# A change to a kernel

A Trainium2 kernel in Tile for eight cores. Each change is traced through the code before it is run; then its result is given, and at the end why.

## The reference

~~~python
import numpy as np
import jax
import jax.numpy as jnp
def _softmax(x, axis=-1):
    return jax.nn.softmax(x, axis=axis)
def _gelu(x):
    return jax.nn.gelu(x, approximate=True)
def _silu(x):
    return jax.nn.silu(x)
def _sigmoid(x):
    return jax.nn.sigmoid(x)
def _layernorm(x, axis=-1, eps=1e-05):
    m = jnp.mean(x, axis=axis, keepdims=True)
    v = jnp.var(x, axis=axis, keepdims=True)
    return (x - m) / jnp.sqrt(v + eps)
def _scatter_add(tgt, idx, src, axis=0):
    return tgt.at[idx].add(src)
def _segment_sum(src, seg, n):
    return jax.ops.segment_sum(src, seg, n)
kernel_name = 'mk_rec_standalone_d1_rec_r8_a2f685'
def setup_float32(seed: int=0):
    np.random.seed(seed)
    _w = jnp.asarray
    def _rec_inputs():
        import jax
        import jax.numpy as jnp
        _rk = jax.random.key(0)
        r_entity_idxs = jax.random.bernoulli(jax.random.fold_in(_rk, 1), 0.5, (1024, 12500)).astype(jnp.float32)
        return r_entity_idxs
    r_entity_idxs = _rec_inputs()
    def _L0_rec_setup():
        import jax, jax.numpy as jnp
        import numpy as np
        BATCH = 256
        N_ENTITIES = 12500
        LATENT = 128
        key = jax.random.key(0)
        k1, k2 = jax.random.split(key)
        entity_idxs = jax.random.randint(k1, (BATCH, N_ENTITIES), 0, 2).astype(jnp.float32)
        W = jax.random.normal(k2, (LATENT, N_ENTITIES), dtype=jnp.float32) * (1.0 / np.sqrt(N_ENTITIES))
        return {'entity_idxs': entity_idxs, 'W': W}
    _L0_rec_all = _L0_rec_setup()
    _L0_rec_in = {k: v for k, v in _L0_rec_all.items() if k in ('W',)}
    del _L0_rec_all
    return {'r_entity_idxs': r_entity_idxs, 'L0_rec_W': _L0_rec_in['W']}
def reference_float32(r_entity_idxs, L0_rec_W):
    import jax
    import jax.numpy as jnp
    def _L0_rec_ref(entity_idxs, W):
        import jax, jax.numpy as jnp
        import numpy as np
        BATCH = 256
        N_ENTITIES = 12500
        LATENT = 128
        entities = jnp.einsum('be,le->bl', entity_idxs, W)
        s = jnp.sum(entity_idxs, axis=1)
        s_safe = jnp.where(s != 0, s, 1.0)
        scale = jnp.where(s != 0, 1.0 / s_safe, 1.0)
        return entities * scale[:, None]
    y = _L0_rec_ref(r_entity_idxs, L0_rec_W)
    return y
_drawn_inputs = setup_float32
def setup_float32(seed=0):
    import zlib
    import numpy as np
    out = dict(_drawn_inputs(seed))
    spreads = {}
    factors = {}
    for name, (base, spread) in spreads.items():
        noise = np.random.default_rng([zlib.crc32(name.encode()), seed]).standard_normal(out[name].shape)
        drawn = base * np.exp(spread * noise) if base else spread * noise
        out[name] = jnp.asarray(drawn.astype(out[name].dtype))
    for name, factor in factors.items():
        out[name] = (out[name] * factor).astype(out[name].dtype)
    return out
def setup_inputs():
    return {k: jnp.asarray(v).astype(jnp.bfloat16) for k, v in setup_float32(0).items()}
def reference(**inputs):
    out = reference_float32(**{k: v.astype(jnp.float32) for k, v in inputs.items()})
    return jax.tree.map(lambda v: v.astype(jnp.bfloat16), out)
~~~

## The kernel

This version passes the check below.

~~~python
import concourse.bass as bass
from concourse import mybir
from concourse.libnrt import ArmIdentity
from concourse.masks import make_identity
from concourse.replica_groups import get_dma_mask_from_physical
BF = mybir.dt.bfloat16
F32 = mybir.dt.float32
U32 = mybir.dt.uint32
ALU = mybir.AluOpType
P = 128
E = 12500
CE = 1536
G = CE // 4
NB = 8
CB = G // 64
REM0 = 8 * CE
REM = E - REM0
LOADS = [(0, 8), (8, 8), (16, 8), (24, 6), (30, 2)]
R1 = 5
R2 = NB - R1
GROUPS = [list(range(8))]
PE_, ACT_, POOL_, SP_, DVE_ = (
    mybir.EngineType.PE,
    mybir.EngineType.Activation,
    mybir.EngineType.Pool,
    mybir.EngineType.SP,
    mybir.EngineType.DVE,
)
def input_shard_spec():
    return {}
def kernel(tc, ins, outs):
    nc = tc.nc
    x, w, out = ins["r_entity_idxs"], ins["L0_rec_W"], outs[0]
    phys_of = {a.logical: a.pa for a in (ArmIdentity(k, n=128) for k in range(128))}
    def mask(src, dst):
        return get_dma_mask_from_physical(phys_of[src].phys, phys_of[dst].phys)
    def arrivals(dst):
        base = dst - dst % 8
        return sum(
            mask(s, dst).bit_count() for s in range(base, base + 8) if s != dst
        )
    with (
        tc.tile_pool(name="sb", bufs=1) as sb,
        tc.tile_pool(name="ps", bufs=1, space=bass.MemoryType.PSUM) as ps,
        tc.manual_schedule(engines={PE_, ACT_, DVE_, POOL_, SP_}),
    ):
        ident = sb.tile([P, P], BF, name="ident")
        junk = sb.tile([P, 512], BF, name="junk")
        wst = sb.tile([P, 4, G], BF, name="wst")
        wtr = sb.tile([P, CB, P], U32, name="wtr")
        wt1 = sb.tile([P, CB, 2, 129], BF, name="wt1")
        xst = [sb.tile([P, n, G], BF, name=f"xst{h0}") for h0, n in LOADS]
        def pieces(k):
            for t, (h0, n) in zip(xst, LOADS):
                a, b = max(h0, 4 * k), min(h0 + n, 4 * k + 4)
                if a < b:
                    yield t, a - h0, a - 4 * k, b - a
        xtr = [sb.tile([P, CB, P], U32, name=f"xtr{k}") for k in range(NB)]
        xl = sb.tile([P, 256], BF, name="xl")
        wl = sb.tile([P, 256], BF, name="wl")
        xlt = sb.tile([P, 2, P], BF, name="xlt")
        wlt = sb.tile([P, 2, 129], BF, name="wlt")
        part = [sb.tile([P, 130], BF, name=f"part{k}") for k in range(R1)]
        recv1 = sb.tile([P, 9, 130], BF, name="recv1")
        recv2 = sb.tile([P, R2, 9, 130], BF, name="recv2")
        ygat = sb.tile([P, R1, P], BF, name="ygat")
        y1 = sb.tile([P, P], BF, name="y1")
        y2 = sb.tile([P, R2, P], BF, name="y2")
        small = sb.tile([P, R2 + 1, 4], F32, name="small")
        part += [recv2[:, k, 7, :] for k in range(R2)]
        nc.vector.memset(junk[:].bitcast(F32), 0.0)
        nc.vector.memset(recv1[:].bitcast(F32), 0.0)
        nc.vector.memset(recv2[:].bitcast(F32), 0.0)
        nc.vector.memset(ygat[:].bitcast(F32), 0.0)
        for arm in tc.SwitchCoreId([SP_], n=128):
            r = arm.logical % 8
            c0 = r * CE
            lb = (r - 1) % 8
            def load(dst, src, rows, gs=range(4)):
                for g in gs:
                    nc.sync.dma_start(
                        out=dst[32 * g : 32 * g + 32, :, :],
                        in_=src[rows, c0 + g * G : c0 + (g + 1) * G].rearrange(
                            "(h i) e -> i h e", i=32
                        ),
                    )
            for j, (h0, n) in enumerate(LOADS):
                rows = slice(32 * h0, 32 * (h0 + n))
                if j == 0:
                    load(xst[j][:], x, rows, [0, 1])
                    load(wst[:], w, slice(0, P))
                    load(xst[j][:], x, rows, [2, 3])
                else:
                    load(xst[j][:], x, rows)
                if j == 1:
                    nc.sync.dma_start(out=xl[:], in_=x[lb * P : (lb + 1) * P, E - 256 : E])
                    nc.sync.dma_start(out=wl[:], in_=w[:, E - 256 : E])
        make_identity(nc, ident[:])
        nc.gpsimd.memset(wt1[:, :, :, 128:129], 1.0)
        nc.gpsimd.memset(wlt[:, :, 128:129], 1.0)
        warm = ps.tile([P, 512], F32, name="warm")
        def idle(n):
            for _ in range(n):
                nc.tensor.matmul(
                    warm[:], lhsT=junk[:, 0:128], rhs=junk[:], start=True, stop=True
                )
        idle(12)
        def turn(dst, src, c0, c1):
            nc.vector.transpose(
                out=dst[:, c0:c1, :].rearrange("p c (h i) -> p h c i", i=32),
                in_=src.bitcast(U32)[:, :, 32 * c0 : 32 * c1],
            )
        for c in range(0, CB, 2):
            turn(wtr[:], wst[:], c, c + 2)
            nc.scalar.copy(
                out=wt1[:, c : c + 2, :, 0:128].rearrange("p c t l -> p c l t"),
                in_=wtr[:, c : c + 2, :].bitcast(BF).rearrange("p c (l t) -> p c l t", t=2),
            )
        def evac(dst, acc):
            nc.scalar.copy(out=dst[:, 0:128], in_=acc[:, 0:128])
            nc.scalar.copy(out=dst.bitcast(F32)[:, 64:65], in_=acc[:, 128:129])
        def stage(k, acc, step):
            ps_ = list(pieces(k))
            for n, (t, a, b, m) in enumerate(ps_):
                st = step if n == len(ps_) - 1 else CB
                for c0 in range(0, CB, st):
                    turn(
                        xtr[k][:, :, 32 * b : 32 * (b + m)], t[:, a : a + m, :], c0, c0 + st
                    )
            xb = xtr[k][:].bitcast(BF).rearrange("p c (b t) -> p c t b", t=2)
            for c in range(CB):
                for t in range(2):
                    nc.tensor.matmul(
                        acc[:, 0:129],
                        lhsT=xb[:, c, t, :],
                        rhs=wt1[:, c, t, :],
                        start=(c == 0 and t == 0),
                        stop=(c == CB - 1 and t == 1),
                    )
            evac(part[k][:] if k < R1 else part[k], acc)
        def left():
            tp = ps.tile([P, 4, P], BF, name="tp")
            sizes = [128, REM - 128]
            o = 256 - REM
            for q, sz in enumerate(sizes):
                nc.tensor.transpose(tp[0:sz, q, :], xl[:, o + q * P : o + q * P + sz], ident[:])
                nc.tensor.transpose(
                    tp[0:sz, 2 + q, :], wl[:, o + q * P : o + q * P + sz], ident[:]
                )
            for q, sz in enumerate(sizes):
                nc.scalar.copy(out=xlt[0:sz, q, :], in_=tp[0:sz, q, :])
                nc.scalar.copy(out=wlt[0:sz, q, 0:128], in_=tp[0:sz, 2 + q, :])
            al = ps.tile([P, 512], F32, name="accl", tag="acc", bufs=2)
            for q, sz in enumerate(sizes):
                nc.tensor.matmul(
                    al[:, 0:129],
                    lhsT=xlt[0:sz, q, :],
                    rhs=wlt[0:sz, q, :],
                    start=q == 0,
                    stop=q == 1,
                )
            evac(recv1[:, 8, :], al)
            evac(recv2[:, R2 - 1, 8, :], al)
        def fold(acc, srcs, fresh):
            for j, s in enumerate(srcs):
                nc.tensor.matmul(
                    acc[:, 0:128],
                    lhsT=ident[:],
                    rhs=s,
                    start=fresh and j == 0,
                    stop=j == len(srcs) - 1,
                    skip_group_check=not fresh,
                )
        def divisor(sm, got):
            nc.vector.reduce_sum(
                out=sm[:, 0:1],
                in_=got.bitcast(F32)[:, :, 64:65].rearrange("p r o -> p (r o)"),
                axis=mybir.AxisListType.X,
            )
            nc.vector.scalar_tensor_tensor(
                out=sm[:, 1:2],
                in0=sm[:, 0:1],
                scalar=0.0,
                in1=sm[:, 0:1],
                op0=ALU.is_equal,
                op1=ALU.add,
            )
            nc.vector.reciprocal(out=sm[:, 2:3], in_=sm[:, 1:2])
        with tc.collective(
            replica_groups=GROUPS, shared_outs=[recv1[:], recv2[:], ygat[:]], sems=R2 + 3
        ) as cc:
            s1, s3, own, *s2 = cc.sems
            sent = [0] * 8
            def push(me, to, dst, src, sem):
                pa = phys_of[to]
                m = mask(me, to)
                sent[me % 8] += m.bit_count()
                cc.remote_dma(
                    dst,
                    src,
                    remote_sem=sem,
                    local_sem=own,
                    dma_engine_mask=m,
                    pid=pa.pnc,
                    routing_id=pa.rid,
                )
            acc = [
                ps.tile([P, 512], F32, name=f"acc{k}", tag="acc", bufs=2)
                if k < R1
                else ps.tile([P, 512], F32, name=f"acc{k}")
                for k in range(NB)
            ]
            for k in range(NB - 1):
                stage(k, acc[k], CB if k else 2)
                if k == 1:
                    left()
                idle(1)
            for arm in tc.SwitchCoreId([POOL_], n=128):
                me, r = arm.logical, arm.logical % 8
                sent[r] = 0
                for k in range(R1):
                    if r == k + 1:
                        nc.gpsimd.tensor_copy(recv1[:, r, :], part[k][:])
                    else:
                        push(me, me - r + k + 1, recv1[:, r, :], part[k][:], s1)
                if 1 <= r <= R1:
                    cc.wait_inc(s1, arrivals(me), acquire=[recv1[:, 0:8, :]])
            accr = ps.tile([P, 512], F32, name="accr")
            fold(accr, [recv1[:, j, 0:128] for j in (8, *range(8))], True)
            stage(NB - 1, acc[NB - 1], 2)
            divisor(small[:, R2, :], recv1[:])
            nc.scalar.mul(y1[:], accr[:, 0:128], small[:, R2, 2:3])
            for arm in tc.SwitchCoreId([POOL_], n=128):
                me, r = arm.logical, arm.logical % 8
                base = me - r
                for k in range(R2):
                    if r:
                        push(me, base, recv2[:, k, r - 1, :], part[R1 + k], s2[k])
                        if r == R1 + 1 + k:
                            push(me, base, recv2[:, k, 8, :], recv1[:, 8, :], s2[k])
                if 1 <= r <= R1:
                    push(me, base, ygat[:, r - 1, :], y1[:], s3)
                if not r:
                    for k in range(R2):
                        extra = R1 + 1 + k
                        n = arrivals(me)
                        if extra < 8:
                            n += mask(base + extra, me).bit_count()
                        cc.wait_inc(s2[k], n, acquire=[recv2[:, k, 0:7, :]] + ([recv2[:, k, 8, :]] if extra < 8 else []))
                    cc.wait_inc(
                        s3,
                        sum(mask(base + q, me).bit_count() for q in range(1, R1 + 1)),
                        acquire=[ygat[:]],
                    )
                cc.wait_inc(own, sent[r], block_collective=True)
            for k in range(R2):
                fold(acc[R1 + k], [recv2[:, k, j, 0:128] for j in (8, *range(7))], False)
                divisor(small[:, k, :], recv2[:, k, :, :])
                nc.scalar.mul(y2[:, k, :], acc[R1 + k][:, 0:128], small[:, k, 2:3])
        nc.sync.dma_start(
            out=out[0 : R1 * P, :].rearrange("(k p) l -> p k l", p=P), in_=ygat[:]
        )
        for k in range(R2):
            eng = nc.scalar if k % 2 else nc.sync
            eng.dma_start(out=out[(R1 + k) * P : (R1 + k + 1) * P, :], in_=y2[:, k, :])
~~~

## The check

Each version is built for the chip and then run in the instruction-level simulator with its race detector on. The run must end, and the outputs must be finite and agree with the reference within bounds. A version can fail by a data race, a semaphore race, a deadlock, NaN or inf, wrong values, a read of memory that it has not written, or a refusal by the build. The simulator fills memory that was never written with NaN and refuses most reads of bytes that still belong to an earlier tile. Tile gives a tile its slot at its first write; tiles of one tag take their slots in the order in which the code first writes them, while other ready work may be reordered; a deadlock over slots is found when the kernel is built. The race detector takes semaphore waits and drains, with what follows from them, as order. Queue order serves between TensorE's matmuls and transposes, except in the row-tile case below; on another engine it does not order a compute instruction's write after an earlier compute instruction's read, whatever the distance. It also counts as data races, when nothing orders them, two engines on one PSUM bank and 32-partition quadrant, reads included; two matmuls from different row tiles of one tiling mode into one bank and quadrant; and two Pool instructions in which different Q7 cores both read or both write the same 16 partitions, the cores being counted from each operand's start partition. A wait on an engine's compute instruction covers its earlier compute instructions. Most reads of SBUF or PSUM bytes last written under another tensor's name are refused, padding included.

## Change 1, to the kernel above

~~~diff
--- before.py
+++ after.py
@@ -15,7 +15,7 @@
 CB = G // 64
 REM0 = 8 * CE
 REM = E - REM0
-LOADS = [(0, 8), (8, 8), (16, 8), (24, 6), (30, 2)]
+LOADS = [(0, 8), (8, 8), (16, 8), (24, 8)]
 R1 = 5
 R2 = NB - R1
 GROUPS = [list(range(8))]
@@ -90,8 +90,16 @@
                     load(xst[j][:], x, rows, [0, 1])
                     load(wst[:], w, slice(0, P))
                     load(xst[j][:], x, rows, [2, 3])
+                elif j < len(LOADS) - 1:
+                    load(xst[j][:], x, rows)
                 else:
-                    load(xst[j][:], x, rows)
+                    for h in range(n):
+                        nc.sync.dma_start(
+                            out=xst[j][:, h, :],
+                            in_=x[
+                                32 * (h0 + h) : 32 * (h0 + h + 1), c0 : c0 + CE
+                            ].rearrange("i (g e) -> g i e", g=4),
+                        )
                 if j == 1:
                     nc.sync.dma_start(out=xl[:], in_=x[lb * P : (lb + 1) * P, E - 256 : E])
                     nc.sync.dma_start(out=wl[:], in_=w[:, E - 256 : E])
@@ -120,13 +128,16 @@
             nc.scalar.copy(out=dst[:, 0:128], in_=acc[:, 0:128])
             nc.scalar.copy(out=dst.bitcast(F32)[:, 64:65], in_=acc[:, 128:129])
         def stage(k, acc, step):
-            ps_ = list(pieces(k))
-            for n, (t, a, b, m) in enumerate(ps_):
-                st = step if n == len(ps_) - 1 else CB
-                for c0 in range(0, CB, st):
-                    turn(
-                        xtr[k][:, :, 32 * b : 32 * (b + m)], t[:, a : a + m, :], c0, c0 + st
-                    )
+            for t, a, b, m in pieces(k):
+                for h, n in [(0, m)] if k < 6 else [(h, 1) for h in range(m)]:
+                    st = step if h == m - 1 or k < 6 else CB
+                    for c0 in range(0, CB, st):
+                        turn(
+                            xtr[k][:, :, 32 * (b + h) : 32 * (b + h + n)],
+                            t[:, a + h : a + h + n, :],
+                            c0,
+                            c0 + st,
+                        )
             xb = xtr[k][:].bitcast(BF).rearrange("p c (b t) -> p c t b", t=2)
             for c in range(CB):
                 for t in range(2):
@@ -138,18 +149,21 @@
                         stop=(c == CB - 1 and t == 1),
                     )
             evac(part[k][:] if k < R1 else part[k], acc)
-        def left():
+        sizes = [128, REM - 128]
+        def left_turn():
+            o = 256 - REM
             tp = ps.tile([P, 4, P], BF, name="tp")
-            sizes = [128, REM - 128]
-            o = 256 - REM
             for q, sz in enumerate(sizes):
-                nc.tensor.transpose(tp[0:sz, q, :], xl[:, o + q * P : o + q * P + sz], ident[:])
+                nc.tensor.transpose(
+                    tp[0:sz, q, :], xl[:, o + q * P : o + q * P + sz], ident[:]
+                )
                 nc.tensor.transpose(
                     tp[0:sz, 2 + q, :], wl[:, o + q * P : o + q * P + sz], ident[:]
                 )
             for q, sz in enumerate(sizes):
                 nc.scalar.copy(out=xlt[0:sz, q, :], in_=tp[0:sz, q, :])
                 nc.scalar.copy(out=wlt[0:sz, q, 0:128], in_=tp[0:sz, 2 + q, :])
+        def left():
             al = ps.tile([P, 512], F32, name="accl", tag="acc", bufs=2)
             for q, sz in enumerate(sizes):
                 nc.tensor.matmul(
@@ -212,9 +226,12 @@
             ]
             for k in range(NB - 1):
                 stage(k, acc[k], CB if k else 2)
-                if k == 1:
+                if k < 2:
+                    idle(1)
+                if k == 2:
+                    left_turn()
+                if k == 3:
                     left()
-                idle(1)
             for arm in tc.SwitchCoreId([POOL_], n=128):
                 me, r = arm.logical, arm.logical % 8
                 sent[r] = 0
@@ -223,11 +240,14 @@
                         nc.gpsimd.tensor_copy(recv1[:, r, :], part[k][:])
                     else:
                         push(me, me - r + k + 1, recv1[:, r, :], part[k][:], s1)
+                if r > R1:
+                    k = r - R1 - 1
+                    push(me, me - r, recv2[:, k, 8, :], recv1[:, 8, :], s2[k])
                 if 1 <= r <= R1:
                     cc.wait_inc(s1, arrivals(me), acquire=[recv1[:, 0:8, :]])
             accr = ps.tile([P, 512], F32, name="accr")
             fold(accr, [recv1[:, j, 0:128] for j in (8, *range(8))], True)
-            stage(NB - 1, acc[NB - 1], 2)
+            stage(NB - 1, acc[NB - 1], 3)
             divisor(small[:, R2, :], recv1[:])
             nc.scalar.mul(y1[:], accr[:, 0:128], small[:, R2, 2:3])
             for arm in tc.SwitchCoreId([POOL_], n=128):
@@ -236,8 +256,6 @@
                 for k in range(R2):
                     if r:
                         push(me, base, recv2[:, k, r - 1, :], part[R1 + k], s2[k])
-                        if r == R1 + 1 + k:
-                            push(me, base, recv2[:, k, 8, :], recv1[:, 8, :], s2[k])
                 if 1 <= r <= R1:
                     push(me, base, ygat[:, r - 1, :], y1[:], s3)
                 if not r:
@@ -252,7 +270,6 @@
                         sum(mask(base + q, me).bit_count() for q in range(1, R1 + 1)),
                         acquire=[ygat[:]],
                     )
-                cc.wait_inc(own, sent[r], block_collective=True)
             for k in range(R2):
                 fold(acc[R1 + k], [recv2[:, k, j, 0:128] for j in (8, *range(7))], False)
                 divisor(small[:, k, :], recv2[:, k, :, :])
@@ -263,3 +280,5 @@
         for k in range(R2):
             eng = nc.scalar if k % 2 else nc.sync
             eng.dma_start(out=out[(R1 + k) * P : (R1 + k + 1) * P, :], in_=y2[:, k, :])
+        for arm in tc.SwitchCoreId([POOL_], n=128):
+            cc.wait_inc(own, sent[arm.logical % 8], block_collective=True)
~~~

### Trace

1. The diff in order.
 - `LOADS` has four entries; the last is `(24, 8)`, so `xst3` becomes [128, 8, 384] and `xst4` goes.
 - The last load becomes eight DMAs, each writing `xst[3][:, h, :]` from 32 rows of `x`.
 - `stage` loses the per-piece step rule; k of 6 and 7 turn one 32-row block at a time into `xtr[k]`.
 - `left` is split: `left_turn` (tile `tp`, `xlt`, `wlt`) and `left` (`accl`, tag `acc`).
 - `left_turn` runs after stage 2, `left` after stage 3, `idle(1)` only after stages 0 and 1.
 - The push of `recv1[:, 8, :]` into `recv2[:, k, 8, :]` moves to the first Pool switch; the last stage takes step 3.
 - The wait on `own` leaves the second Pool switch and goes to a third one, after the collective block and the output DMAs.

2. New load. For h=0, g=0..3, the source `x[768:800, c0:c0+1536]` is viewed as [4, 32, 384] and the target is [128, 384]. Both hold 49152 elements. Element order is g, i, e against partition 32g+i, then e. That is the placement the old loop gave with `dst[32*g : 32*g+32]`. For h=7 the rows are 992 to 1023, the last of 1024. For core 7, c0 is 10752 and the end 12288 is below 12500. The destination steps partitions only in dim 0. Does the differing rank trouble the builder? The printed lines do not show a rank rule, and the counts and order agree.

3. `pieces` and `turn`. k=0 gives (xst0, 0, 0, 4); k=5 gives (xst2, 4, 0, 4); k=6 gives (xst3, 0, 0, 4); k=7 gives (xst3, 4, 0, 4). CB is 384/64 = 6. For k below 6 there is one trip with n=4 and st=step: 2 for k=0 (c0=0, 2, 4), 6 otherwise. For k=7, h=0..2 uses st=6 and h=3 uses st=3, with c0=0 and 3. The target `xtr[7][:, 0:3, 96:128]` has 3 blocks of 32; the source is 96 uint32 columns of one row block. The four h trips cover columns 0 to 127 of every c, so each element that the matmuls read is written. All partitions start at 0, so no quadrant question arises.

4. Does the split of `left` starve a slot of tag `acc`? First writes in code order are acc0, acc1, acc2, acc3, accl, acc4 over two slots: 0, 1, 0, 1, 0, 1. accl needs acc2 released, whose readers are the two `evac` copies of stage 2, earlier on ScalarE. acc4 needs acc3's `evac`, also earlier. No later instruction is needed by an earlier one. Banks: warm, tp, two acc, acc5, acc6, acc7, accr make 8, as before.

5. `left_turn` writes `xlt[0:128, 0]`, `xlt[0:84, 1]`, and the matching `wlt`, since REM is 212. `left` reads exactly those, plus column 128 from the Pool memset. `sizes` is now defined outside both. This closes.

6. The moved push. r=6 gives k=0, r=7 gives k=1; the old condition `r == R1 + 1 + k` gave the same pairs. The source `recv1[:, 8, :]` is written by `evac` in `left`, traced before this switch. The target is untouched by core 0's own writes within the collective: those are `[:, k, 7, :]` and `[:, 2, 8, :]`. Core 0's wait adds `mask(base + extra, me).bit_count()` for extra 6 and 7, so the totals on `s2[0]` and `s2[1]` stand. Each wait asks for the full total, so an earlier arrival cannot satisfy it in place of a missing one.

7. Moved wait. `cc.wait_inc(own, sent[arm.logical % 8], block_collective=True)` now reads `sent` after the second switch has been traced in full. What does `sent` hold then? It is a Python list of eight, indexed by `me % 8`, while `SwitchCoreId([POOL_], n=128)` has arms for 128 ids. The use of `arm.logical % 8`, of `base = me - r` and of `phys_of` over 128 fits that.

8. First switch: each arm does `sent[r] = 0` and then pushes. For r=1, each of arms 1, 9, ..., 121 resets the entry and sends four pushes (k=1..4; k=0 is the local copy). After the loop the entry stands for four pushes.

9. Second switch: nothing resets `sent`. Arm 1 adds three pushes into `recv2` and one of `y1`, reaching eight. In the old code arm 1's wait stood at that point inside the arm, and read eight pushes' worth, which is right for logical core 1. Arm 9 then adds four more, arm 17 four more, up to arm 121: sixteen arms of four make 64.

10. Third switch: arm 1 now reads 4 + 64 = 68 pushes' worth of mask bits. Core 1 executes only its own arm and issues 8 pushes, so `own` stops at about an eighth of the awaited value. For r=6: five pushes and the moved one make 6, plus 16 times 3, 54 against 9 issued. For r=0 the second switch adds nothing, so core 0 awaits its true five pushes. Does any line reset `sent` between, or save a value per arm? None: the only assignment is `sent[r] = 0` in the first switch, and it runs before all second-switch additions.

11. Could another increment fill the gap on cores 1 to 7? `own` is passed only as `local_sem` of each core's own pushes. No other printed line increments it. The wait cannot be met on any schedule.

12. Leaving the block is a second doubt: `cc` is used after its `with`, and the lines that say whether its semaphores are still valid there are left out. The data side does not suffer, since `part`, `recv1` and `y1` are not overwritten after the pushes, and the outputs read `ygat` and `y2`.

13. Weighing: the loads, transposes, slots and moved push close. The moved wait picks up a count accumulated over sixteen arms per residue, so cores 1 to 7 wait for increments that never come. If the switch yielded only eight arms, the count would be right; the per-arm reset and the modulo tell against that. The forecast is a hang at the final Pool wait.

Verdict before the run: it deadlocks (chance of passing: 14 in 100).

### Result

The version deadlocked.

~~~text
concourse.bass_interp.DeadlockException: Deadlock detected!
 Core 1 deadlocked waiting for Sem103 (collective_2_88), sem=112 is_ge 1072 in instruction I-6280
 Core 1 deadlocked waiting for Sem97 (barrier_Pool_Activation_PE_DVE_SP_release), sem=0 is_ge 1 in instruction I-6414
~~~

## Trying a fix

Steps 7 to 11 found it: the final Pool wait on `own` reads the sum over sixteen arms. With A and B mask bits in core 1's two switches, `sem=112` is A + B and 1072 is A + 16B, giving A = 48, B = 64. `sent` needs one entry per arm.

~~~diff
--- before.py
+++ after.py
@@ -205,9 +205,9 @@
         ) as cc:
             s1, s3, own, *s2 = cc.sems
-            sent = [0] * 8
+            sent = [0] * 128
             def push(me, to, dst, src, sem):
                 pa = phys_of[to]
                 m = mask(me, to)
-                sent[me % 8] += m.bit_count()
+                sent[me] += m.bit_count()
                 cc.remote_dma(
                     dst,
@@ -235,5 +235,5 @@
             for arm in tc.SwitchCoreId([POOL_], n=128):
                 me, r = arm.logical, arm.logical % 8
-                sent[r] = 0
+                sent[me] = 0
                 for k in range(R1):
                     if r == k + 1:
@@ -282,3 +282,3 @@
             eng.dma_start(out=out[(R1 + k) * P : (R1 + k + 1) * P, :], in_=y2[:, k, :])
         for arm in tc.SwitchCoreId([POOL_], n=128):
-            cc.wait_inc(own, sent[arm.logical % 8], block_collective=True)
+            cc.wait_inc(own, sent[arm.logical], block_collective=True)
~~~

Each arm now keeps its own total across both switches, so core 1 waits for 112, the value its semaphore already reached. Core 0 keeps its first-switch total. The wait stays after the output DMAs. What remains open is what the deadlock hid: the use of `cc` after its block, the earlier push into `recv2[:, k, 8, :]`, and the new load. The moved push keeps its totals and its source is not rewritten, so passing is likely. Chance of passing: 82 in 100.

The patched version passed the check.

The pass confirms that core 1 no longer waits for more than its pushes supply; the patched version was not run on a chip. The patch cures the fault, adds no order and gives up no part of the change. The reset `sent[me] = 0` is now redundant. The split A = 48, B = 64 assumes equal masks in all arms of one residue, a guess at left-out lines. No hunk was tested alone.

## Why change 1 failed

A value read while the kernel is traced is fixed at that point, with whatever all the arms traced so far have added. This rule comes from the code. In the passing kernel the wait stood inside the second switch, so arm 1 read the entry before arms 9, 17, ..., 121 added theirs. Those later arms read too much, but cores 0 to 7 run none of them. A chip would hang too, since no push supplies the rest.

The trace in hindsight. The forecast was right, and by the right cause. Steps 9 and 10 decided it. Step 10 is false in "about an eighth of the awaited value": the message gives 112 of 1072, nearer a tenth. The claim in steps 11 and 13 that cores 1 to 7 all wait is derived, since the message shows core 1 only.

Step 12 rested on left-out lines. The patched version passed with `cc` still used after its `with`, so that use is accepted by the build and the simulator. Step 2's doubt about the rank of the new load is settled the same way.

To carry over. When a wait whose total is a Python value filled while tracing moves past a switch, recompute that value at its new place, over every traced arm and not only the arm a core runs.
